# A change to a kernel

A Trainium2 kernel in raw Bass. Each change is traced through the code before it is run; then its result is given, and at the end why.

## The inputs

From the reference program:

~~~python
kernel_name = 'mk_lm_tower_d1_tok_ids1024_r4_ac8eb6'
~~~

The reference program's inputs, by name, type and shape:

~~~text
x: int32 [2, 2048]
L0_tok_emb: float32 [8000, 256]
L0_tok_wq: float32 [256, 256]
L0_tok_bq: float32 [256]
L0_tok_wk: float32 [256, 256]
L0_tok_bk: float32 [256]
L0_tok_wv: float32 [256, 256]
L0_tok_bv: float32 [256]
L0_tok_wo: float32 [256, 256]
L0_tok_bo: float32 [256]
L0_attn_f_in_w: float32 [1024, 256]
L0_attn_f_conv_w: float32 [512, 4]
L0_attn_f_conv_b: float32 [512]
L0_attn_f_xproj_w: float32 [48, 512]
L0_attn_f_dt_w: float32 [512, 16]
L0_attn_f_dt_b: float32 [512]
L0_attn_f_A_log: float32 [512, 16]
L0_attn_f_D: float32 [512]
L0_attn_f_out_w: float32 [256, 512]
L0_attn_b_in_w: float32 [1024, 256]
L0_attn_b_conv_w: float32 [512, 4]
L0_attn_b_conv_b: float32 [512]
L0_attn_b_xproj_w: float32 [48, 512]
L0_attn_b_dt_w: float32 [512, 16]
L0_attn_b_dt_b: float32 [512]
L0_attn_b_A_log: float32 [512, 16]
L0_attn_b_D: float32 [512]
L0_attn_b_out_w: float32 [256, 512]
L0_ffn_U1: float32 [256, 64]
L0_ffn_V1: float32 [64, 1024]
L0_ffn_b1: float32 [1024]
L0_ffn_U2: float32 [1024, 64]
L0_ffn_V2: float32 [64, 256]
L0_ffn_b2: float32 [256]
~~~

## The kernel

This version passes the check below. Parts that the changes do not touch are left out, as marked.

~~~python
import concourse.bass as bass
from concourse import mybir
from contextlib import ExitStack, contextmanager
import numpy as np
FP32 = mybir.dt.float32
BF16 = mybir.dt.bfloat16
I32 = mybir.dt.int32
U32 = mybir.dt.uint32
ALU = mybir.AluOpType
ACT = mybir.ActivationFunctionType
AX = mybir.AxisListType
P = 128
B, S, D = 2, 2048, 256
T = B * S
VOCAB = 8000
H, DK = 16, 16
HG = 4
G = B * H // HG
PARTS = 3
Q_PART = [0, 0, 1, 1, 0, 2, 1]
K_PART = [0, 1, 0, 1, 2, 0, 2]
KQ = DK * len(Q_PART)
KQM = KQ + PARTS
CH = 512
NC = S // CH
NT = S // P
KD = D // P
VW = 32
LN_EPS = 1e-5
DI, DS, DC, R = 512, 16, 4, 16
ND = DI // P
TC = 1024
X_B, X_C, X_DT = 0, 32, 64
X_BC = (X_B, X_C)
XPW = X_DT + R
FF, RK = 1024, 64
TWO_BF16_ONES = float(np.array([0x3F803F80], np.uint32).view(np.float32)[0])
ONE = 1
@contextmanager
def semaphores(nc):
    taken = []
# ... lines 42 to 48 stand in the diff
    nc.all_engine_barrier()
def identity(pool, tile, cleared, done):
    pool.memset(tile, 0.0).then_inc(cleared, 1)
    pool.wait_ge(cleared, ONE + 1)
    pool.affine_select(out=tile, in_=tile, compare_op=ALU.not_equal, fill=1.0, base=0,
                       pattern=[[-1, tile.shape[1]]], channel_multiplier=1).then_inc(done, 1)
def embed_and_project(nc, sem, x, emb, weights, biases, q_scr, k_scr, v_all):
    with ExitStack() as ctx:
        def sb(name, shape, dt):
            return ctx.enter_context(nc.sbuf_tensor(name, shape, dt))
        def pb(name, shape, dt):
            return ctx.enter_context(nc.psum_tensor(name, shape, dt))
        ident = sb("p_ident", [P, P], FP32)
        w_sb = [sb(f"p_w{n}", [P, KD, D], FP32) for n in "qkv"]
        b_col = [sb(f"p_b{n}", [P, KD], FP32) for n in "qk"]
        bv_row = sb("p_bv", [P, D], FP32)
        NI = T // P
        ids_i = sb("p_ids_i", [NI, P], I32)
        ids_f = sb("p_ids_f", [NI, 4, P], FP32)
        ids_t = sb("p_ids_t", [P, NI], U32)
        ids_c = sb("p_ids_c", [P, 2, 4], U32)
        rows = sb("p_rows", [P, 2, 4, D], FP32)
        hT = sb("p_hT", [P, 2, KD, CH], FP32)
        full = [sb(f"p_full{n}", [P, KD, CH], FP32) for n in "qk"]
        rest = sb("p_rest", [P, KD, CH], FP32)
        parts = [sb(f"p_parts{n}", [P, 2, PARTS, KD, CH], BF16) for n in "qk"]
        ps_t = pb("p_ps_t", [P, KD, CH], FP32)
        ps_qk = [pb(f"p_ps_{n}", [P, KD, CH], FP32) for n in "qk"]
        ps_v = pb("p_ps_v", [P, 4, D], FP32)
        ids_in = sem("ids_in")
        w_in = sem("w_in")
        cleared, ident_ok = sem("p_cleared"), sem("p_ident_ok")
        ids_step, ids_col, ids_ok = sem("ids_step"), sem("ids_col"), sem("ids_ok")
        ids_copied = sem("ids_copied")
        rows_in = [sem("rows_in0", 0), sem("rows_in1", 0)]
        rows_free = sem("rows_free")
        ht_ps, ht_ok = sem("ht_ps"), sem("ht_ok")
        mm_done = [sem("q_mm"), sem("k_mm")]
        v_mm, v_ok = sem("v_mm"), sem("v_ok")
        full_ok = [sem("q_full"), sem("k_full")]
        step = sem("p_split_step")
        parts_ok = [sem("q_parts"), sem("k_parts")]
        stored = [[sem(f"{n}_stored{p}") for p in range(2)] for n in "qk"]
        def chunks(eng):
            with eng.Fori(0, B) as b:
                with eng.Fori(0, NC // 2) as j:
                    for buf in range(2):
                        yield b, j * 2 + buf, b * NC + j * 2 + buf, buf
        with nc.Block() as block:
            @block.sync
            def _(sp):
                sp.dma_start(ids_i[:, :], x.rearrange("b (n p) -> (b n) p", p=P)).then_inc(ids_in, 16)
                for w, src in zip(w_sb, weights):
                    sp.dma_start(w[:, :, :], src.rearrange("(k p) n -> p k n", p=P)).then_inc(w_in, 16)
                for bc, src in zip(b_col, biases):
                    sp.dma_start(bc[:, :], src.rearrange("(k p) -> p k", p=P),
                                 allow_slow_non_contiguous=True).then_inc(w_in, 16)
                sp.dma_start(bv_row[:, :], biases[2].partition_broadcast(P)).then_inc(w_in, 16)
                for b, c, n, buf in chunks(sp):
                    for a, scr in enumerate((q_scr, k_scr)):
                        sp.wait_ge(parts_ok[a], ONE + n + 1)
                        for i in range(PARTS):
                            dst = scr[i, bass.ds(b, 1), :, bass.ds(c * CH, CH)].rearrange("b (k p) s -> p (b k) s", p=P)
                            sp.dma_start(dst, parts[a][:, buf, i]).then_inc(stored[a][buf], 16)
                for a in range(2):
                    for buf in range(2):
                        sp.wait_ge(stored[a][buf], ONE + 16 * PARTS * B * NC // 2)
            @block.gpsimd
            def _(pool):
                identity(nc.gpsimd, ident[:, :], cleared, ident_ok)
                for b, c, n, buf in chunks(pool):
                    pool.wait_ge(rows_free, ONE + n + 1)
                    pool.wait_ge(ids_ok, ONE + 1)
                    nc.gpsimd.tensor_copy(ids_c[:, buf], ids_t[:, bass.ds(n * 4, 4)]).then_inc(ids_copied, 1)
                    pool.wait_ge(ids_copied, ONE + n + 1)
                    pool.nop(nofuse=True)
                    for t in range(4):
                        nc.gpsimd.indirect_dma_start(
                            rows[:, buf, t], None, emb,
                            bass.IndirectOffsetOnAxis(ids_c[:, buf, t:t + 1], 0)).then_inc(rows_in[buf], 16)
            @block.tensor
            def _(pe):
# ... lines 131 to 135 left out
                pe.sem_inc(rows_free, 2)
                for b, c, n, buf in chunks(pe):
                    pe.wait_ge(rows_in[buf], (n - buf) * 32 + 64)
                    pe.wait_ge(ht_ok, ONE + n)
                    for t in range(4):
                        for k in range(KD):
                            last = nc.tensor.transpose(ps_t[:, k, t * P:(t + 1) * P],
                                                       rows[:, buf, t, k * P:(k + 1) * P], ident[:, :])
# ... lines 144 to 146 left out
                    pe.sem_inc(rows_free, 1)
# ... lines 148 to 174 left out
            def _(dve):
# ... lines 176 to 186 left out
                for b, c, n, buf in chunks(dve):
# ... lines 188 to 201 left out
                    for g in range(H // HG):
                        cols = slice(g * HG * DK, (g + 1) * HG * DK)
                        last = nc.vector.tensor_tensor(
                            v_all[:, bass.ds(b, 1), g, bass.ds(c * 4, 4)].rearrange("p b t d -> p (b t) d"),
                            ps_v[:, :, cols],
                            bv_row[:, None, cols].to_broadcast([P, 4, HG * DK]), ALU.add)
                    last.then_inc(v_ok, 1)
def weight_transposes(nc, sem, sb, ident, banks, dirs, win_scr, xp_scr, dtw_scr, ow_scr):
# ... lines 210 to 241 left out
    def transpose(pe, i):
        src, rows, cols, _ = blocks[i]
# ... lines 244 to 247 left out
        nc.tensor.transpose(banks[i % len(banks)][0:cols, 0:rows], src, ident[0:rows, 0:rows]).then_inc(transposed, 1)
    def copy(act, i):
        _, rows, cols, dsts = blocks[i]
# ... lines 251 to 264 left out
def attention(nc, sem, q_scr, k_scr, v_all, o_scr, weights):
    with ExitStack() as ctx:
# ... lines 267 to 291 left out
        ones_ok = sem("ones_ok")
# ... lines 293 to 325 left out
        with nc.Block() as block:
            @block.sync
            def _(sp):
                def load(g, buf, heads=range(HG), parts=range(len(Q_PART))):
                    for h in heads:
                        for stack, scr, part in ((k_st, k_scr, K_PART), (q_st, q_scr, Q_PART)):
                            src = scr.rearrange("a b (g h d) s -> a (b g) h d s", h=HG, d=DK)
                            for i in parts:
                                a = part[i]
                                rows = src[a, bass.ds(g, 1), h].rearrange("g d s -> (g d) s")
                                dst = stack[i * DK:(i + 1) * DK, buf]
                                if stack is k_st:
                                    sp.dma_start(dst[:, h], rows).then_inc(loaded[buf][h], 16)
                                else:
                                    sp.dma_start(dst[:, :, h], rows.rearrange("d (c s) -> d c s", s=CH)
# ... lines 341 to 356 left out
                def store_out(g, c):
                    sp.wait_ge(o_copied, ONE + g * NC + c + 1)
                    for h in range(HG):
                        sp.dma_start(o_scr[bass.ds(g, 1), h, :, bass.ds(c * CH, CH)].rearrange("g r s -> (g r) s"),
                                     o_sb[h * VW:h * VW + DK + 1, :]).then_inc(o_stored, 16)
# ... lines 362 to 375 left out
            def _(pool):
                nc.gpsimd.memset(v_st[:, :, :, :, :], 0.0).then_inc(consts, 1)
                pool.wait_ge(consts, ONE + 1)
                nc.gpsimd.memset(v_st[:, :, :, :, DK:DK + 1], 1.0).then_inc(consts, 1)
# ... lines 380 to 384 left out
                def stage_v(g, buf):
                    pool.nop(nofuse=True)
                    nc.gpsimd.tensor_copy(
                        v_st[:, buf, :, :, 0:DK],
                        v_all.rearrange("p b g t (h d) -> p (b g) t h d", d=DK)[:, bass.ds(g, 1)]
# ... lines 390 to 415 left out
            def _(pe):
# ... lines 417 to 444 left out
                def chunk(g, buf, c, v_buf, m_buf, m_c, with_neg):
                    e = g * NC + c
                    pe.wait_ge(neg_in, ONE + 16 * PARTS * (e + 1))
                    taken = 0
                    def maximum():
                        nonlocal taken
                        if m_buf is not None:
                            loads = 16 * len(Q_PART) * (g + (3 if buf else 2)) if m_buf != buf else None
                            max_blocks(e + AHEAD, m_buf, m_c, taken, taken + 1, loads)
                            taken += 1
# ... lines 455 to 508 left out
            def _(act):
# ... lines 510 to 517 left out
                def chunk(g, c, first, with_neg):
                    e = g * NC + c
                    for t in range(NT):
                        if t >= 1 or not first:
                            act.wait_ge(pv_done, ONE + e * NT + t - 1)
                        for half in range(2):
# ... lines 524 to 526 left out
                            nc.scalar.activation(probs[:, t % 2, 2 * half:2 * half + 2], ps_s[half][:, :, :], ACT.Exp,
                                                 scale=float(DK) ** -0.5).then_inc(exped, 1)
                        if t == 0 and not first:
                            copy_out(e)
                act.sem_inc(exped, 2)
# ... lines 532 to 544 left out
                act.wait_ge(w_stored, ONE + 8 * 16)
            @block.vector
            def _(dve):
                def maxima(m):
                    for i in range(BLK):
                        dve.wait_ge(m_scored, ONE + m * BLK + i + 1)
                        if i == 0:
                            dve.wait_ge(neg_ok, ONE + m)
                        nc.vector.reduce_max(mx[:, i // NC, i % NC:i % NC + 1], bank(i), AX.X).then_inc(m_maxed, 1)
                    dve.wait_ge(m_maxed, ONE + m * BLK + BLK + 2)
                    dve.wait_ge(neg_split, ONE + m)
                    nc.vector.reduce_max(neg[:, :], mx[:, :, :], AX.X, negate=True).then_inc(neg_ok, 1)
                for buf in range(2):
                    nc.vector.memset(k_st[96:128, buf].rearrange("p h s -> p (h s)").bitcast(FP32),
                                     TWO_BF16_ONES).then_inc(ones_ok, 1)
                dve.sem_inc(m_maxed, 2)
                with dve.Fori(0, G * NC) as m:
                    maxima(m)
def normalize(nc, dve, h, stats, mv, std, rstd, xn, sems, n):
    step, mv_ok, std_ok, xn_ok = sems
    for t in range(4):
        last = nc.vector.bn_stats(stats[:, t], h[:, t])
    last.then_inc(step, 1)
    dve.wait_ge(step, ONE + 2 * n + 1)
    dve.nop(nofuse=True)
    for t in range(4):
        last = nc.vector.bn_aggr(mv[:, t], stats[:, t])
    last.then_inc(mv_ok, 1)
    dve.wait_ge(std_ok, ONE + n + 1)
    nc.vector.reciprocal(rstd, std).then_inc(step, 1)
    dve.wait_ge(step, ONE + 2 * n + 2)
    for t in range(4):
        last = nc.vector.tensor_scalar(xn[:, t], h[:, t], mv[:, t, 0:1], rstd[:, t:t + 1], ALU.subtract, ALU.mult)
    last.then_inc(xn_ok, 1)
def batch_chunks(eng):
    with eng.Fori(0, B) as b:
        with eng.Fori(0, NC // 2) as j:
            for buf in range(2):
                yield b, j * 2 + buf, b * NC + j * 2 + buf, buf
def in_steps(eng, begin, finish):
    chunks = T // CH
    begin(0, 0)
    with eng.Fori(0, chunks // 2 - 1) as i:
        for buf in (1, 0):
            n = 2 * i + 2 - buf
            begin(n, buf)
            finish(n - 1, 1 - buf)
    begin(chunks - 1, 1)
    finish(chunks - 2, 0)
    finish(chunks - 1, 1)
def attention_out(nc, sem, o_scr, inv_scr, wo, bo, h_scr, xn_scr):
    with ExitStack() as ctx:
        def sb(name, shape, dt):
            return ctx.enter_context(nc.sbuf_tensor(name, shape, dt))
        def pb(name, shape, dt):
            return ctx.enter_context(nc.psum_tensor(name, shape, dt))
        ident = sb("o_ident", [P, P], FP32)
        w = sb("o_w", [P, KD, D], FP32)
        bias = sb("o_bias", [P, D], FP32)
        eps = sb("o_eps", [P, 1], FP32)
        o_in = sb("o_in", [P, 2, KD, CH], FP32)
        inv = sb("o_inv", [P, 2, KD, CH], FP32)
        sums = sb("o_sums", [P, CH], FP32)
        o_n = sb("o_n", [P, 2, KD, CH], FP32)
        h = sb("o_h", [P, 2, 4, D], FP32)
        xn = sb("o_xn", [P, 2, 4, D], FP32)
        xt = sb("o_xt", [P, 2, KD, CH], FP32)
        stats = sb("o_stats", [P, 4, 6], FP32)
        mv = sb("o_mv", [P, 4, 2], FP32)
        std, rstd = sb("o_std", [P, 4], FP32), sb("o_rstd", [P, 4], FP32)
        ps_h = pb("o_ps_h", [P, 2, 4, D], FP32)
        ps_t = pb("o_ps_t", [P, 2, KD, CH], FP32)
        w_in, cleared, ident_ok = sem("o_w_in"), sem("o_cleared"), sem("o_ident_ok")
        in_ok = [sem("o_in0"), sem("o_in1")]
        sums_in, inv_stored = sem("o_sums_in"), sem("o_inv_stored")
        inv_ok, on_ok, h_ps, h_ok = sem("o_inv_ok"), sem("o_on_ok"), sem("o_h_ps"), sem("o_h_ok")
        step, mv_ok, std_ok, xn_ok = sem("o_step"), sem("o_mv_ok"), sem("o_std_ok"), sem("o_xn_ok")
        eps_ok = sem("o_eps_ok")
        t_ps, t_ok = sem("o_t_ps"), sem("o_t_ok")
        h_stored, x_stored = [sem("o_hs0"), sem("o_hs1")], [sem("o_xs0"), sem("o_xs1")]
# ... lines 625 to 640 stand in the diff
                    for m in range(KD):
                        src = o_scr.rearrange("(b g) h r s -> b (g h) r s", b=B)[bass.ds(b, 1), m * heads:(m + 1) * heads, :,
# ... lines 643 to 648 stand in the diff
                                     .to_broadcast([heads, DK, CH])).then_inc(in_ok[buf], 16)
            @block.gpsimd
            def _(pool):
                identity(nc.gpsimd, ident[:, :], cleared, ident_ok)
                nc.gpsimd.memset(eps[:, :], LN_EPS).then_inc(eps_ok, 1)
            @block.tensor
            def _(pe):
                pe.wait_ge(w_in, ONE + 32)
                pe.wait_ge(ident_ok, ONE + 1)
                def transposes(n, buf):
                    pe.wait_ge(xn_ok, ONE + n + 1)
                    pe.wait_ge(t_ok, ONE + n - buf)
                    for t in range(4):
                        for k in range(KD):
                            last = nc.tensor.transpose(ps_t[:, buf, k, t * P:(t + 1) * P], xn[:, buf, t, k * P:(k + 1) * P],
                                                       ident[:, :])
                    last.then_inc(t_ps, 1)
                def project(n, buf):
                    pe.wait_ge(on_ok, ONE + n + 1)
                    pe.wait_ge(h_ok, ONE + n - buf)
                    for t in range(4):
                        for k in range(KD):
                            last = nc.tensor.matmul(ps_h[:, buf, t], o_n[:, buf, k, t * P:(t + 1) * P], w[:, k],
                                                    start=k == 0, stop=k == KD - 1)
                    last.then_inc(h_ps, 1)
# ... lines 674 to 679 stand in the diff
                    nc.scalar.activation(std[:, :], mv[:, :, 1], ACT.Sqrt, bias=eps[:, :]).then_inc(std_ok, 1)
                    act.wait_ge(t_ps, ONE + n + 1)
                    act.wait_ge(x_stored[buf], ONE + (n - buf) * 8)
                    nc.scalar.activation(xt[:, buf], ps_t[:, buf], ACT.Copy).then_inc(t_ok, 1)
                    act.dma_start(h_scr[bass.ds(n * 4, 4)].rearrange("t p d -> p t d"), h[:, buf]).then_inc(h_stored[buf], 16)
                    act.wait_ge(t_ok, ONE + n + 1)
                    act.dma_start(xn_scr[bass.ds(b, 1), :, bass.ds(c * CH, CH)].rearrange("b (k p) s -> p (b k) s", p=P),
                                  xt[:, buf]).then_inc(x_stored[buf], 16)
                for buf in range(2):
                    act.wait_ge(h_stored[buf], ONE + 16 * B * NC // 2)
                    act.wait_ge(x_stored[buf], ONE + 16 * B * NC // 2)
            @block.vector
            def _(dve):
                def scale(n, buf):
                    dve.wait_ge(in_ok[buf], ONE + (n - buf) * 32 + 64)
                    dve.wait_ge(h_ps, ONE + n - buf)
                    nc.vector.tensor_tensor(o_n[:, buf], o_in[:, buf], inv[:, buf], ALU.mult).then_inc(on_ok, 1)
                def norm(n, buf):
                    dve.wait_ge(h_ps, ONE + n + 1)
                    dve.wait_ge(h_stored[buf], ONE + (n - buf) * 8)
                    nc.vector.tensor_tensor(h[:, buf], ps_h[:, buf], bias[:, None, :].to_broadcast([P, 4, D]),
                                            ALU.add).then_inc(h_ok, 1)
                    dve.wait_ge(h_ok, ONE + n + 1)
                    dve.wait_ge(t_ps, ONE + n - buf)
                    normalize(nc, dve, h[:, buf], stats, mv, std[:, :], rstd[:, :], xn[:, buf], (step, mv_ok, std_ok, xn_ok), n)
                dve.wait_ge(sums_in, ONE + 16 * NC)
                nc.vector.reciprocal(sums[:, :], sums[:, :]).then_inc(inv_ok, 1)
                dve.wait_ge(w_in, ONE + 32)
                in_steps(dve, scale, norm)
def mamba(nc, sem, tag, backward, w, win_scr, xp_scr, dtw_scr, xn_scr, y_scr):
    with ExitStack() as ctx:
        def sb(name, shape, dt):
            return ctx.enter_context(nc.sbuf_tensor(tag + name, shape, dt))
        def pb(name, shape, dt):
            return ctx.enter_context(nc.psum_tensor(tag + name, shape, dt))
        def sem_(name):
            return sem(tag + name)
        win = sb("win", [P, KD, 2 * DI], FP32)
        xc = sb("xc", [P, ND, S], FP32)
        zs = sb("zs", [P, ND, S], FP32)
        delta = sb("delta", [P, ND, S], FP32)
        du = sb("du", [P, ND, S], FP32)
        bc_parts = sb("bc_parts", [PARTS * DS, 2, S], BF16)
        sel = sb("sel", [PARTS * DS, DS, P], BF16)
        ident = sb("ident", [P, P], FP32)
        wxp = sb("wxp", [P, ND, XPW], FP32)
        wdt = sb("wdt", [R, DI], FP32)
        conv_w = sb("conv_w", [P, ND, DC], FP32)
        cols = sb("cols", [P, 3, ND], FP32)
        a_log = sb("a_log", [P, ND, DS], FP32)
        a_cur = sb("a_cur", [P, 2, DS], FP32)
        diag = sb("diag", [P, 2, P], FP32)
        carry = sb("carry", [P, DS, 2], FP32)
        PAD = DC - 1
        XH = S + PAD + 1
        words = KD * S + 2 * XH + 2 * CH + 2 * PARTS * CH // 2 + CH
        stage = sb("stage", [P, max(words, 12 * TC)], FP32)
        at = 0
        def carve(shape):
            nonlocal at
            size = 1
            for s in shape:
                size *= s
            view = stage[:, at:at + size]
            at += size
            names = "abc"[:len(shape)]
            if len(shape) == 1:
                return view
            return view.rearrange(f"p ({' '.join(names)}) -> p {' '.join(names)}", **dict(zip(names, shape)))
        xn = carve([KD, S])
        xh = carve([2, XH])
        dt_in = carve([2, CH])
        split = carve([2 * PARTS * CH // 2]).bitcast(BF16).rearrange("p (b a s) -> p b a s", b=2, a=PARTS)
        rest = carve([CH])
        at = 0
        bc = carve([4, TC]).rearrange("p (n i) s -> p n i s", i=2)
        da = carve([4, TC])
        hs = carve([4, TC])
        ps_y = pb("ps_y", [P, 2, TC], FP32)
        ps_bc = [pb(f"ps_bc{i}", [P, TC], FP32) for i in range(2)]
# ... lines 760 to 795 left out
        with nc.Block() as block:
            @block.sync
            def _(sp):
# ... lines 799 to 808 left out
                with sp.Fori(0, B) as b:
# ... lines 810 to 822 left out
                sp.wait_ge(stored, ONE + 16 * B * NCP * NTC)
            @block.gpsimd
            def _(pool):
# ... lines 826 to 834 left out
                pool.sem_inc(g_ok, 4)
                pool.sem_inc(sel_ok, 1)
# ... lines 837 to 843 left out
                with pool.Fori(0, B) as b:
# ... lines 845 to 851 left out
            def _(pe):
# ... lines 853 to 918 left out
                pe.sem_inc(summed, 4)
                with pe.Fori(0, B) as b:
# ... lines 921 to 943 left out
            def _(act):
                act.sem_inc(up_ok, 4)
# ... lines 946 to 995 left out
                with act.Fori(0, B) as b:
# ... lines 997 to 1030 left out
            def _(dve):
                dve.wait_ge(w_in, ONE + 7 * 16)
                dve.wait_ge(ident_ok, ONE + 1)
                dve.sem_inc(u_ok, 2)
                dve.sem_inc(y_ok, 1)
# ... lines 1036 to 1092 left out
                with dve.Fori(0, B) as b:
# ... lines 1094 to 1128 left out
def mamba_out_and_ffn(nc, sem, y_scr, ow_scr, h_scr, u1, v1, b1, u2, v2, b2, out):
# ... lines 1130 to 1132 left out
    with ExitStack() as ctx:
# ... lines 1134 to 1178 left out
        with nc.Block() as block:
# ... lines 1180 to 1247 left out
            def _(act):
# ... lines 1249 to 1278 left out
                act.sem_inc(g_ok, 2)
# ... lines 1280 to 1306 left out
def lm_tower(nc, a, out):
    def scratch(name, shape, dt):
        return nc.dram_tensor(name, shape, dt, kind="Internal").ap()
    q_scr = scratch("q_scr", [PARTS, B, D, S], BF16)
    k_scr = scratch("k_scr", [PARTS, B, D, S], BF16)
    o_scr = scratch("o_scr", [G, HG, DK + 1, S], FP32)
    inv_scr = scratch("inv_scr", [B * H, S], FP32)
    h_scr = scratch("h_scr", [T // P, P, D], FP32)
    xn_scr = scratch("xn_scr", [B, D, S], FP32)
    y_scr = scratch("y_scr", [2, B, DI, S], FP32)
# ... lines 1317 to 1322 left out
    with nc.sbuf_tensor("v_all", [P, B, H // HG, NT, HG * DK], FP32) as v_all:
# ... lines 1324 to 1326 left out
        with semaphores(nc) as sem:
            attention(nc, sem, q_scr, k_scr, v_all, o_scr, (dirs, win_scr, xp_scr, dtw_scr, ow_scr))
    with semaphores(nc) as sem:
        attention_out(nc, sem, o_scr, inv_scr, a["L0_tok_wo"], a["L0_tok_bo"], h_scr, xn_scr)
# ... lines 1331 to 1337 left out
def kernel(**inputs):
# ... lines 1339 to 1346 left out
    out = nc.dram_tensor("out_0_dram", (B, S, D), FP32, kind="ExternalOutput").ap()
# ... lines 1348 to 1350 left out
~~~

## The check

Each version is built for the chip and then run in the instruction-level simulator with its race detector on. The run must end, and the outputs must be finite and agree with the reference within bounds. A version can fail by a data race, a semaphore race, a deadlock, NaN or inf, wrong values, a read of memory that it has not written, or a refusal by the build. The simulator fills memory that was never written with NaN and refuses most reads of bytes that still belong to an earlier tile.

## Change 1, to the kernel above

~~~diff
--- before.py
+++ after.py
@@ -42,7 +42,7 @@
     def sem(name, start=ONE):
         taken.append(nc.alloc_semaphore(name=name))
         if start:
-            nc.sync.sem_inc(taken[-1], start)
+            (nc.vector, nc.tensor, nc.gpsimd)[len(taken) % 3].sem_inc(taken[-1], start)
         return taken[-1]
     yield sem
     nc.clear_and_free_semaphores(taken)
@@ -625,16 +625,8 @@
         with nc.Block() as block:
             @block.sync
             def _(sp):
-                rows = B * H
-                for q in range(NC):
-                    sp.dma_start(sums[q * rows:(q + 1) * rows, :],
-                                 o_scr[:, :, DK, q * CH:(q + 1) * CH].rearrange("g h s -> (g h) s")).then_inc(sums_in, 16)
                 sp.dma_start(w[:, :, :], wo.rearrange("(k p) n -> p k n", p=P)).then_inc(w_in, 16)
                 sp.dma_start(bias[:, :], bo.partition_broadcast(P)).then_inc(w_in, 16)
-                sp.wait_ge(inv_ok, ONE + 1)
-                for q in range(NC):
-                    sp.dma_start(inv_scr[:, q * CH:(q + 1) * CH], sums[q * rows:(q + 1) * rows, :]).then_inc(inv_stored, 16)
-                sp.wait_ge(inv_stored, ONE + 16 * NC)
                 heads = P // DK
                 for b, c, n, buf in batch_chunks(sp):
                     sp.wait_ge(on_ok, ONE + n - buf)
@@ -643,6 +635,8 @@
                                                                                bass.ds(c * CH, CH)]
                         src = src.rearrange("b h r s -> (b h) r s")
                         sp.dma_start(o_in[:, buf, m], src[:, 0:DK]).then_inc(in_ok[buf], 16)
+                    sp.wait_ge(inv_stored, ONE + 16 * NC)
+                    for m in range(KD):
                         scale = inv_scr.rearrange("(b h) s -> b h s", b=B)[bass.ds(b, 1), m * heads:(m + 1) * heads,
                                                                            bass.ds(c * CH, CH)]
                         sp.dma_start(inv[:, buf, m], scale.rearrange("b h s -> (b h) s")[:, None, :]
@@ -674,6 +668,13 @@
                 in_steps(pe, project, transposes)
             @block.scalar
             def _(act):
+                rows = B * H
+                for q in range(NC):
+                    act.dma_start(sums[q * rows:(q + 1) * rows, :],
+                                  o_scr[:, :, DK, q * CH:(q + 1) * CH].rearrange("g h s -> (g h) s")).then_inc(sums_in, 16)
+                act.wait_ge(inv_ok, ONE + 1)
+                for q in range(NC):
+                    act.dma_start(inv_scr[:, q * CH:(q + 1) * CH], sums[q * rows:(q + 1) * rows, :]).then_inc(inv_stored, 16)
                 act.wait_ge(eps_ok, ONE + 1)
                 for b, c, n, buf in batch_chunks(act):
                     act.wait_ge(mv_ok, ONE + n + 1)
~~~

### Trace

1. Hunks in order.
 - `sem()`: the start increment of 1 moves from `nc.sync` to `(nc.vector, nc.tensor, nc.gpsimd)[len(taken) % 3]`, for every section of the kernel.
 - `attention_out`, sync: four loads of `sums` (`sums_in`), the wait on `inv_ok`, four stores to `inv_scr` (`inv_stored`) and the wait on `inv_stored` leave the head of the queue.
 - `attention_out`, sync loop: the `m` loop splits in two. Two `o_in` loads come first, then `sp.wait_ge(inv_stored, ONE + 16 * NC)`, then two `inv` loads. `in_ok[buf]` is touched by both.
 - `attention_out`, scalar: the removed loads, `inv_ok` wait and stores are placed before `act.wait_ge(eps_ok, ONE + 1)`.

2. Index and legality of hunk 1. `taken.append` runs before `len(taken)`, so the first semaphore picks index 1 (tensor), the second 2 (gpsimd), the third 0 (vector). All three engines already issue `sem_inc` elsewhere: `dve.sem_inc(m_maxed, 2)`, `pe.sem_inc(rows_free, 2)`, `pool.sem_inc(g_ok, 4)`. Semaphores with start 0 (`rows_in`) still get nothing, though they advance the count.

3. Can a missing start increment let a wait through early? Every shown wait on a started semaphore has the form `ONE + k`. If the start has not arrived, the count is one lower than intended, so the wait only holds longer. An early pass is impossible; the start increment has no wait ahead of it within its section, so a hold for ever is impossible too.

4. Can a first wait of value 1 be met by a real increment instead of the start?
 - `sp.wait_ge(on_ok, ONE + n - buf)` at n=0 is 1. Vector raises `on_ok` only after `in_ok[0]` reaches 65, which needs sync DMAs issued after this wait. Only the start can meet it. At n=1, buf=1 the target is again 1 and has already been passed.
 - `dve.wait_ge(h_ps, ONE + n - buf)` at n=0: tensor raises `h_ps` after `on_ok >= 2`, hence after this wait.
 - `pe.wait_ge(h_ok, ONE + n - buf)`: vector's add waits `h_ps >= 2`, raised by the matmuls behind this wait.
 - `pe.wait_ge(t_ok, ...)`: scalar raises `t_ok` after `t_ps >= 2`, raised behind this wait.
 - `x_stored` and `h_stored` at 1: the first is waited by scalar before its own store; the second by vector before the `h` that leads, through `mv_ok`, to scalar's store.
 Each is closed by its chain.

5. Semaphores that get a bulk start as well. `rows_free` is the eleventh in `embed_and_project` (`ids_in` 1, `w_in` 2, `p_cleared` 3, `p_ident_ok` 4, `ids_step` 5, `ids_col` 6, `ids_ok` 7, `ids_copied` 8, `rows_in` 9 and 10). 11 % 3 = 2, so gpsimd starts it, and gpsimd is its waiter. Values: 1, then +2 by tensor is 3; n=0 needs 2, n=1 needs 3, n=2 needs 4, which requires tensor's first `pe.sem_inc(rows_free, 1)`. The count holds. For `exped`, `m_maxed`, `up_ok`, `summed` and `g_ok`, many waits are left out; step 3's one-sided argument covers them for early passing.

6. Was sync's program order carrying something? Formerly a wait on a sync-loaded `w_in` implied that sync's starts had been issued. Does a printed line rely on that? `identity` gives a case without it: gpsimd raises `cleared` by 1 right away and waits `ONE + 1`, which needs both increments in either order. DMA totals such as `w_in >= 33` need start plus both full 16s, so no partial count substitutes for a landing. The order of a start against real increments does not enter any shown total.

7. Clears. `nc.clear_and_free_semaphores(taken)` comes after the block, then `nc.all_engine_barrier()`. The next section's starts on vector, tensor and gpsimd lie behind that barrier. Within a section a start precedes its engine's block body, so it is issued before that engine leaves the block. All five engines' waits already depended on the block's end before the clear, so the new issuers have the same position.

8. The `sums` chain. Scalar issues four loads, 32 rows each, partitions 0-31 to 96-127: `sums_in` reaches 1 + 64 = 65. Vector's first wait is `ONE + 16 * NC` = 65; then the in-place `reciprocal` raises `inv_ok` to 2. Scalar waits 2, then stores four blocks, `inv_stored` to 65. The Trainium skill's DMA page says only the full increments mean the data landed, and that DMAs on one queue are not ordered; both hand-overs here go through full counts, none through queue order.

9. Reads of `inv_scr`. Sync waits 65 before the first `inv` load at n=0, so all four column blocks have landed. At n=1 to n=7 the wait is already met and nothing raises it again. `sums` is not rewritten, and its last reads are covered by sync's wait before the section ends.

10. Does moving `o_in` ahead of the wait expose something? `o_in` reads `o_scr` rows 0 to 15, `sums` reads row 16; both only read. `o_scr` comes from the attention section, separated by the barrier; the waits that finish those stores are in lines left out, and the former code read `o_scr` at the very start of this section too, now from scalar behind the same all-engine barrier.

11. `in_ok[buf]` per trip: two `o_in` plus two `inv` at 16 make 64. Vector waits 65 at n=0 and n=1, 1+64+64 = 129 at n=2, and 1 + 6*32 + 64 = 257 at n=6. Reuse of both `o_in[:, buf]` and `inv[:, buf]` is gated by the single `on_ok` wait at the top, before either loop: n=2 waits 3, meaning the products of chunks 0 and 1 are done. Neither load is ungated.

12. Cycle check. Scalar waits only on vector's reciprocal, which waits only on scalar's earlier loads. Sync waits on scalar's stores; vector's `w_in` comes from sync DMAs issued before any wait. Tensor waits on `w_in`, gpsimd's `ident_ok`, vector and scalar's `t_ok`. Scalar then meets `eps_ok` and `mv_ok` as formerly. No cycle.

13. Names and operands. `rows` is now defined in scalar's body before use; sync's remaining lines use `heads`, still defined there. `src` belongs to the first `m` loop, `scale` to the second. Scalar issues plain float32 copies, which the Trainium skill's DMA page allows from ACT.

14. Weighing: no early pass, no cycle, no unwritten read. The riskiest new access is sync's read of `inv_scr` written from scalar's queue, closed by `sp.wait_ge(inv_stored, ONE + 16 * NC)`. The remaining doubt is the spread start increments against waits in left-out lines. The forecast is a pass.

Verdict before the run: it passes the check (chance of passing: 84 in 100).

### Result

The version failed with a semaphore race.

~~~text
SemaphoreRace: SP (I-673) waits for semaphore $109 ones_ok >= 2, which can be met by PE (I-634) (incremented it to 1), DVE (I-9390) (incremented it to 2) and also by DVE (I-9390) (incremented it to 2), DVE (I-9391) (incremented it to 3): on hardware the wait may pass after either.
~~~

## Trying a fix

SP waits for `ones_ok` >= 2. PE (I-634) now issues its start; DVE (I-9390, I-9391) adds one after each of two memsets. Start plus first memset gives 2, but both memsets also give 2 before PE's start. Vector waits for neither SP nor PE there, so the second memset is ordered after neither the wait nor the start. Formerly SP issued the start ahead of its own wait. The spread `sem_inc` line in `sem()` removed that order for every started semaphore. A repair must place each start before SP's later instructions again. Waiting on the semaphore itself could be met by a real increment, as with `cleared`; a separate count per starting engine cannot. Mending `sem()` covers all sections and keeps the spread.

~~~diff
--- before.py
+++ after.py
@@ -39,12 +39,19 @@
 @contextmanager
 def semaphores(nc):
-    taken = []
+    taken, begun, counts = [], [], [0, 0, 0]
     def sem(name, start=ONE):
+        if not begun:
+            begun.extend([nc.alloc_semaphore(name=f"{name}_begun{i}") for i in range(3)])
         taken.append(nc.alloc_semaphore(name=name))
         if start:
-            (nc.vector, nc.tensor, nc.gpsimd)[len(taken) % 3].sem_inc(taken[-1], start)
+            e = len(taken) % 3
+            eng = (nc.vector, nc.tensor, nc.gpsimd)[e]
+            eng.sem_inc(taken[-1], start)
+            eng.sem_inc(begun[e], 1)
+            counts[e] += 1
+            nc.sync.wait_ge(begun[e], counts[e])
         return taken[-1]
     yield sem
-    nc.clear_and_free_semaphores(taken)
+    nc.clear_and_free_semaphores(taken + begun)
     nc.all_engine_barrier()
 def identity(pool, tile, cleared, done):
~~~

Each `begun` semaphore has one incrementing engine, so an increment beyond SP's count follows the counted ones and cannot race. Every start again precedes SP's later instructions, including the `ones_ok` wait and the DMAs that other engines await. The starts wait for nothing, so no cycle arises. Three more semaphores per section are needed, cleared with the rest. The remaining risk is the semaphore total, or a fault in the moved `sums` chain that this one hid; its full counts make that unlikely. Chance of passing: 84 in 100.

The patched version passed the check.

The run confirms that the restored order satisfies the check in all sections; it was not run on a chip. The patch cures the race and keeps the spread, but orders more than `ones_ok` needs: SP now waits once for each start, so the change no longer spares SP an instruction per start. The try's "A repair must place each start before SP's later instructions again" asks too much: by the rule below, a start of `ones_ok` issued by vector ahead of its two memsets would also remove the race in the message (not run). The `sums` move passed together with this patch. No other printed place needs mending.

## Why change 1 failed

The rule is settled from the tools' source: for a wait for at least a count, an increment that it did not count is safe when ordered after the wait, or after the increments that it counted. Before the change the start stood ahead of the wait in SP's own queue, so the start was always counted, and the second memset followed the first on DVE.

A chip would likely take no harm here (not run). Either way of reaching the count includes the first memset, since the Trainium skill's TensorE page calls VectorE's queue strict FIFO, and a late start only delays the wait. SP's wait line is not printed; it likely guards the loads into `k_st` for buffer 0.

The trace in hindsight. Step 3 went wrong as a test: "An early pass is impossible" is sound arithmetic for one missing start, but it answers only whether data could be read too soon. The check also fails a version for a semaphore race, and lateness does not exclude that.

Step 4 asked the right question, yet only for waits of value 1 in `attention_out`. Step 6 then generalised: "The order of a start against real increments does not enter any shown total." That holds for a wait that needs every increment its semaphore can have received by then, as with `cleared`, but it need not hold where a producer may run ahead of the waiter and nothing orders the start first. The wait that the message names stands in left-out lines, which step 6 did not have.

No step visited `ones_ok = sem("ones_ok")`. The memset covers rows 96:128 of `k_st`, and SP's `load` with i = 6 writes rows 96 to 111, so SP is the natural waiter. Steps 8 to 12 on the `sums` chain are not contradicted by the message, and the patched version passed with that chain unchanged.

To carry over. When a semaphore's starting increment moves to another engine, check each wait for whether later increments could replace the start in its count, not only whether it could pass early. The move makes no such race where an order still puts the start ahead of the wait, or ahead of the increments that could replace it. A producer that increments twice without waiting, as the `ones_ok` memsets do, is one place to look.
